# A change to a kernel

A Trainium2 kernel in raw Bass. Each change is traced through the code before it is run; then its result is given, and at the end why.

## The inputs

The reference program's inputs, by name, type and shape:

~~~text
L0_attn_x: float32 [2, 1024, 256]
L0_attn_Wq: float32 [256, 256]
L0_attn_bq: float32 [256]
L0_attn_Wk: float32 [256, 64]
L0_attn_bk: float32 [64]
L0_attn_Wv: float32 [256, 64]
L0_attn_bv: float32 [64]
L0_attn_Wo: float32 [256, 256]
L0_attn_bo: float32 [256]
L0_ffn_w_gate: int8 [256, 1024]
L0_ffn_w_up: int8 [256, 1024]
L0_ffn_w_down: int8 [1024, 256]
L0_ffn_s_gate: float32 [1024]
L0_ffn_s_up: float32 [1024]
L0_ffn_s_down: float32 [256]
L1_attn_Wq: float32 [256, 2048]
L1_attn_Wk: float32 [256, 2048]
L1_attn_Wv: float32 [256, 2048]
L1_attn_Wa: float32 [256, 16]
L1_attn_ba: float32 [16]
L1_attn_Wb: float32 [256, 16]
L1_attn_bb: float32 [16]
L1_attn_Wg: float32 [256, 2048]
L1_attn_Wo: float32 [2048, 256]
L1_attn_conv_q_w: float32 [2048, 1, 4]
L1_attn_conv_q_b: float32 [2048]
L1_attn_conv_k_w: float32 [2048, 1, 4]
L1_attn_conv_k_b: float32 [2048]
L1_attn_conv_v_w: float32 [2048, 1, 4]
L1_attn_conv_v_b: float32 [2048]
L1_attn_ln_w: float32 [128]
L1_attn_ln_b: float32 [128]
L1_ffn_up_weight: float32 [1024, 256]
L1_ffn_down_weight: float32 [256, 1024]
L1_ffn_up_scale: float32 [1024]
L1_ffn_down_scale: float32 [256]
L1_ffn_output_scale: float32 [1]
~~~

## The kernel

This version passes the check below. Parts that the changes do not touch are left out, as marked.

~~~python
from contextlib import ExitStack, contextmanager
import numpy as np
import concourse.bass as bass
from concourse import mybir
F32 = mybir.dt.float32
F32R = mybir.dt.float32r
BF16 = mybir.dt.bfloat16
ALU = mybir.AluOpType
ACT = mybir.ActivationFunctionType
AX = mybir.AxisListType
B, T, E = 2, 1024, 256
P = 128
NT = B * T // P
TB = T // P
KE = E // P
# ... lines 16 to 19 left out
HALF = 512
# ... lines 21 to 23 left out
    before = nc.snapshot_sems()
# ... lines 25 to 33 left out
def load_and_project(nc, ps, x_tok, cst, dram, w, later):
    with phase(nc) as ctx:
        sb = lambda n, s, d=F32: ctx.enter_context(nc.sbuf_tensor(n, s, d))
        sem = lambda n: nc.alloc_semaphore(n)
# ... lines 38 to 134 left out
        def _(act):
            for g in range(0, NG, 2):
                k, t4 = g % KE, g // KE
                act.wait_ge(transposed, g + 1)
                nc.scalar.activation(xT[:, k, t4 * HALF:(t4 + 1) * HALF], ps[:, g % 2, :], ACT.Copy).then_inc(xT_done_act, 1)
            for m, (kind, c, n) in enumerate(jobs):
# ... lines 141 to 144 left out
                nc.scalar.activation(parts[0:r, m % 2, 0], rot[0:r, m % 2], ACT.Copy).then_inc(high, 1)
                act.wait_ge(high_left, m + 1)
                nc.scalar.activation(parts[0:r, m % 2, 1], rest[0:r, m % 2], ACT.Copy).then_inc(mid, 1)
        @block.vector
        def _(dve):
            for g in range(1, NG, 2):
                k, t4 = g % KE, g // KE
                dve.wait_ge(transposed, g + 1)
                nc.vector.tensor_copy(xT[:, k, t4 * HALF:(t4 + 1) * HALF], ps[:, g % 2, :]).then_inc(xT_done_dve, 1)
# ... lines 154 to 160 left out
            def split(m):
                r = rows[jobs[m][0]]
                dve.wait_ge(high, m + 1)
                nc.vector.tensor_tensor(rest[0:r, m % 2], rot[0:r, m % 2], parts[0:r, m % 2, 0], ALU.subtract).then_inc(high_left, 1)
            def split_low(m):
                r = rows[jobs[m][0]]
                dve.wait_ge(mid, m + 1)
                nc.vector.tensor_tensor(parts[0:r, m % 2, 2], rest[0:r, m % 2], parts[0:r, m % 2, 1],
                                        ALU.subtract).then_inc(low, 1)
# ... lines 170 to 229 left out
def attention(nc, ps, yT, cst, dram):
    with phase(nc) as ctx:
        sb = lambda n, s, d=F32: ctx.enter_context(nc.sbuf_tensor(f"a_{n}", s, d))
        two = lambda n, s, d=F32: [sb(f"{n}{p}", s, d) for p in range(2)]
# ... lines 234 to 238 left out
        SEM = {}
        def sem(name, count, start=0):
            SEM[name] = (nc.alloc_semaphore("a_" + name), count, start)
# ... lines 242 to 249 left out
        qk_in = [nc.alloc_semaphore(f"a_qk_in{p}") for p in range(NB)]
        row_in = [[nc.alloc_semaphore(f"a_row_in{p}{r}") for r in range(2)] for p in range(2)]
        moved, y_in = nc.alloc_semaphore("a_moved"), nc.alloc_semaphore("a_y_in")
        den_in, rec_done, rec_out, rden_in, scaled = (nc.alloc_semaphore(f"a_{n}") for n in ("den_in", "rec_done", "rec_out", "rden_in", "scaled"))
# ... lines 254 to 259 left out
        S1, ST, O = 0, 4, 7
        QK_IN, ROW_IN, MOVED = 16 * 4 * len(Q_RUNS), 16 * 3, 16 * G
        PLACE = {}
        flat = lambda v: v.rearrange("p a b -> p (a b)")
        class Engine:
# ... lines 265 to 277 left out
            def walk(self, name, do):
                order = [(t[0], t.split(".")[1], [int(i) for i in t.split(".")[2:]]) for t in ATT_ORDER[name].split()]
                age = {"A": 0, "B": 1, "C": 2, "D": 3}
                for stage in range(UNITS + 3):
                    for part, step, args in order:
                        if 0 <= stage - age[part] < UNITS:
                            do[step](stage - age[part], *args)
        inc = lambda ins, name: ins.then_inc(SEM[name][0], 1)
        @block.sync
        def _(sp):
            E_ = Engine(sp)
            W = E_.wait
            def load(n):
# ... lines 291 to 294 left out
                for part, (first, count) in enumerate(Q_RUNS):
                    for r in range(2):
# ... lines 297 to 300 left out
                        sp.dma_start(k[p][s, :], bass.AP(src.tensor, src.offset, [[0, count], [TOK, D], [1, T]])).then_inc(qk_in[p], 16)
# ... lines 302 to 312 left out
            def y_load(n):
                if n % 4 == 3:
                    sp.wait_ge(moved, MOVED * (n + 1))
                    y = dram["y"][(n - 3) * G:(n + 1) * G]
                    sp.dma_start(den[:], bass.AP(y.tensor, y.offset + D * T, [[(D + 1) * T, 4 * G], [P, TB], [1, P]])).then_inc(den_in, 16)
                    b, half = n // HKV, n % HKV // 4
                    sp.dma_start(yT[:, half, b * T:(b + 1) * T], y[:, 0:D, :]).then_inc(y_in, 16)
# ... lines 320 to 323 left out
            def rec_load(n):
                if n % 4 == 3:
# ... lines 326 to 329 left out
                    sp.dma_start(rden[:], bass.AP(r.tensor, r.offset, [[T, 4 * G], [0, D], [1, T]])).then_inc(rden_in, 16)
# ... lines 331 to 334 left out
        def _(pool):
            E_ = Engine(pool)
            W = E_.wait
# ... lines 338 to 370 left out
        def _(pe):
            E_ = Engine(pe)
            W = E_.wait
            def scores(n, x):
# ... lines 375 to 378 left out
                bank = PLACE["s1", n, x] = S1 + 2 * E_.slot("S1", 2, ("max", n, x + 1))
# ... lines 380 to 391 left out
            def turn(n):
                W("nm", n, 1)
                bank = PLACE["turn", n] = S1 + 2 * E_.slot("S1", 2, ("nmT", n, 1))
                inc(nc.tensor.transpose(ps[0:G * TB, bank, 0:P], mx[n % 2][:, 0].rearrange("p g i -> p (g i)"), ident[:]), "turned")
            def weights(n, x):
# ... lines 397 to 400 left out
                bank = PLACE["st", n, x] = ST + E_.slot("ST", 3, ("exp", n, x + 1))
# ... lines 402 to 420 left out
        def _(act):
            E_ = Engine(act)
            W = E_.wait
# ... lines 424 to 438 left out
        def _(dve):
            E_ = Engine(dve)
            W = E_.wait
            def maxima(n, x):
# ... lines 443 to 446 left out
                bank = PLACE["s1", n, x]
# ... lines 448 to 467 left out
class Norm:
    def __init__(self, nc, ctx, name, x_tok, cst):
        sb = lambda n, s, d=F32: ctx.enter_context(nc.sbuf_tensor(f"{name}_{n}", s, d))
        sem = lambda n: nc.alloc_semaphore(f"{name}_{n}")
# ... lines 472 to 475 left out
        self.stats, self.eps_in, self.rstd, self.done = sem("stats"), sem("eps_in"), sem("rstd"), sem("normed")
# ... lines 477 to 488 left out
    def statistics(self, dve, n, summed=None):
# ... lines 490 to 492 left out
        if n >= 1:
            dve.wait_ge(self.stats, n)
# ... lines 495 to 501 left out
        ins.then_inc(self.stats, 1)
    def inverse_root(self, pool, n):
        nc = self.nc
        pool.wait_ge(self.stats, n + 1)
# ... lines 506 to 515 left out
def pair_view(ps, bank):
    return ps[:, bank:bank + 2, :].rearrange("p b (h c) -> p (b h) c", c=E)
def output_projection(nc, ps, x_tok, yT, cst, w):
    with phase(nc) as ctx:
        sb = lambda n, s, d=F32: ctx.enter_context(nc.sbuf_tensor(n, s, d))
        sem = lambda n: nc.alloc_semaphore(n)
        wo, bo = sb("o_wo", [P, KE, E]), sb("o_bo", [P, E])
        w_in, biased = sem("o_w_in"), sem("o_biased")
        projected, freed = sem("o_projected"), sem("o_freed")
        norm = Norm(nc, ctx, "o", x_tok, cst)
        block = ctx.enter_context(nc.Block())
        @block.sync
        def _(sp):
            sp.dma_start(wo[:], w["wo"].rearrange("(k p) n -> p k n", p=P)).then_inc(w_in, 16)
            sp.dma_start(bo[:], w["bo"].partition_broadcast(P)).then_inc(w_in, 16)
        @block.tensor
        def _(pe):
            pe.wait_ge(w_in, 32)
            for n in range(BLK):
                if n >= 2:
                    pe.wait_ge(freed, n - 1)
                for a in range(BT):
                    for k in range(KE):
                        last = nc.tensor.matmul(ps[:, 2 + 2 * (n % 2) + a // 2, (a % 2) * E:(a % 2 + 1) * E],
                                                yT[:, k, (n * BT + a) * P:(n * BT + a + 1) * P], wo[:, k, :], start=(k == 0), stop=(k == KE - 1))
                last.then_inc(projected, 1)
        @block.gpsimd
        def _(pool):
            pool.wait_ge(w_in, 32)
            for n in range(BLK):
                nc.gpsimd.tensor_tensor(x_tok[:, n * BT:(n + 1) * BT, :], x_tok[:, n * BT:(n + 1) * BT, :],
                                        bo[:].unsqueeze(1).to_broadcast([P, BT, E]), ALU.add).then_inc(biased, 1)
            for n in range(BLK):
                norm.inverse_root(pool, n)
        @block.vector
        def _(dve):
            for n in range(BLK):
                dve.wait_ge(biased, n + 1)
                dve.wait_ge(projected, n + 1)
                norm.residual(dve, n, pair_view(ps, 2 + 2 * (n % 2)), None, freed)
                norm.statistics(dve, n, freed)
                if n >= 1:
                    norm.normalise(dve, n - 1)
            norm.normalise(dve, BLK - 1)
# ... lines 560 to 562 left out
class Weights:
    def __init__(self, nc, ctx, t, w):
        sb = lambda n, s, d=F32: ctx.enter_context(nc.sbuf_tensor(f"{t}_{n}", s, d))
        self.t, self.w, self.n_up = t, w, w["up"].shape[0]
        self.arrived, self.count = ctx.enter_context(nc.semaphore(f"{t}_w_in")), 0
        pack = 1 if w["up"].dtype == F32 else 4
        self.raw_up, self.raw_down = sb("raw_up", [P, self.n_up, KE, FF // pack], w["up"].dtype), sb("raw_down", [P, NC, E // pack], w["up"].dtype)
        as_stored = (lambda v: v[:]) if pack == 1 else (lambda v: v[:].bitcast(mybir.dt.int8))
        self.up, self.down = as_stored(self.raw_up), as_stored(self.raw_down)
        self.up_scale, self.down_scale, self.out_scale = sb("up_scale", [P, self.n_up, NC]), sb("down_scale", [P, E]), sb("out_scale", [P, 1])
# ... lines 573 to 582 left out
def feed_forward(nc, ps, x_tok, cst, w, gated, out=None):
    t, NU = w.t, w.n_up
    with phase(nc) as ctx:
        sb = lambda n, s, d=F32: ctx.enter_context(nc.sbuf_tensor(f"{t}_{n}", s, d))
        sem = lambda n: nc.alloc_semaphore(f"{t}_{n}")
        xp = sb("xp", [P, 2, 2, KE, HALF], F32R)
        wu, wd = sb("wu", [P, NU, KE, FF], F32R), sb("wd", [P, NC, E], F32R)
        h1 = sb("h1", [P, 2, HALF])
        h = sb("h", [P, DEEP, HALF])
        hp = sb("hp", [P, 2, 2, NC, HALF], F32R)
# ... lines 593 to 598 left out
        norm = Norm(nc, ctx, t, x_tok, cst)
        ident = cst["ident"]
        block = ctx.enter_context(nc.Block())
        D0 = 3 if gated else 4
        UP, DOWN = 2, 6
        @block.sync
        def _(sp):
            if out is not None:
                for n in range(BLK):
                    sp.wait_ge(norm.done, n + 1)
# ... lines 609 to 611 left out
        def _(pe):
# ... lines 613 to 619 left out
            def down(n, a):
# ... lines 621 to 625 left out
                for c in range(NC):
                    for i in range(2):
                        last = nc.tensor.matmul(ps[:, DOWN + a // 2, (a % 2) * E:(a % 2 + 1) * E], hp[:, n % 2, i, c, a * P:(a + 1) * P],
# ... lines 629 to 653 left out
        def _(act):
            act.wait_ge(w.arrived, w.count)
            if gated:
                for s in range(NU):
                    nc.scalar.activation(wu[:, s], w.up[:, s], ACT.Copy).then_inc(cast, 1)
            def high_x(n):
                for k in range(KE):
# ... lines 661 to 663 left out
                    nc.scalar.activation(xp[:, n % 2, 0, k, :], ps[:, k, :], ACT.Copy).then_inc(x_high, 1)
            def high(m):
# ... lines 666 to 669 left out
                nc.scalar.activation(hp[:, n % 2, 0, c, :], h[:, m % DEEP], ACT.Copy).then_inc(h_high, 1)
            high_x(0)
            if gated:
                nc.scalar.activation(wd[:], w.down, ACT.Copy).then_inc(cast_d, 1)
            for n in range(BLK):
                for c in range(NC):
                    m = n * NC + c
                    act.wait_ge(uped, m + 1)
                    if gated:
# ... lines 679 to 691 left out
        def _(pool):
            for n in range(BLK):
                norm.inverse_root(pool, n)
        @block.vector
        def _(dve):
            dve.wait_ge(w.arrived, w.count)
            fl = lambda v: v.rearrange("p a b -> p (a b)")
            if not gated:
# ... lines 700 to 703 left out
                nc.vector.scalar_tensor_tensor(fl(wu[:, 0]), fl(w.up[:, 0]), 0.0, plain(fl(wu[:, 0])), ALU.is_gt, ALU.subtract).then_inc(cast, 1)
            def low_x(n):
                for k in range(KE):
                    dve.wait_ge(x_high, KE * n + k + 1)
                    nc.vector.tensor_tensor(xp[:, n % 2, 1, k, :], ps[:, k, :], plain(xp[:, n % 2, 0, k, :]), ALU.subtract).then_inc(x_low, 1)
            def close(n):
                dve.wait_ge(downed, n + 1)
                norm.residual(dve, n, pair_view(ps, DOWN), w.down_scale[:], freed)
            def low(m):
                n, c = m // NC, m % NC
                dve.wait_ge(h_high, m + 1)
                nc.vector.tensor_tensor(hp[:, n % 2, 1, c, :], h[:, m % DEEP], plain(hp[:, n % 2, 0, c, :]), ALU.subtract).then_inc(h_low, 1)
            low_x(0)
            if not gated:
                dve.wait_ge(neg, 2)
                nc.vector.scalar_tensor_tensor(fl(wd[:]), fl(w.down), 0.0, plain(fl(wd[:])), ALU.is_gt, ALU.subtract).then_inc(cast_d, 1)
                dve.wait_ge(folded, 1)
            for n in range(BLK):
                for c in range(NC):
                    m = n * NC + c
                    if gated:
# ... lines 725 to 733 left out
                    for b in range(BLK):
                        if m == NC * (b + 1) + D0 + BT:
                            close(b)
                        if m == NC * (b + 1) + D0 + BT + 1:
                            norm.statistics(dve, b, freed)
                        if m == NC * (b + 1) + D0 + BT + 2:
                            norm.normalise(dve, b)
# ... lines 741 to 743 left out
            norm.statistics(dve, BLK - 2, freed)
            norm.normalise(dve, BLK - 2)
            close(BLK - 1)
            norm.statistics(dve, BLK - 1, freed)
            norm.normalise(dve, BLK - 1)
# ... lines 749 to 756 left out
def delta_inputs(g):
# ... lines 758 to 766 left out
    return {
        "dw": w.transpose(3, 2, 1, 0, 4), "dpar": par, "wab": np.concatenate([g["L1_attn_Wa"], g["L1_attn_Wb"]], 1),
        "bab": np.concatenate([g["L1_attn_ba"], g["L1_attn_bb"]]), "ln": np.stack([g["L1_attn_ln_w"], g["L1_attn_ln_b"]], 1),
        "wo1": g["L1_attn_Wo"],
# ... lines 771 to 775 left out
def delta_scalars(nc, ps, x_tok, xp, sc, cst, a, alpha_rows, g_rows):
    with phase(nc) as ctx:
        sb = lambda n, s, d=F32: ctx.enter_context(nc.sbuf_tensor(f"e_{n}", s, d))
        sem = lambda n: nc.alloc_semaphore(f"e_{n}")
# ... lines 780 to 796 left out
        spot = lambda t, g: t[:, g % KE, g // KE * HALF:(g // KE + 1) * HALF]
# ... lines 798 to 807 left out
        def _(pool):
            nc.gpsimd.memset(ones[:], 1.0).then_inc(ones_made, 1)
            for g in range(NG):
                pool.wait_ge(high, g + 1)
                pool.wait_ge(whole, g + 1)
                nc.gpsimd.tensor_tensor(spot(xp[:, 1], g), spot(xT, g), spot(xp[:, 0], g).bitcast(F32), ALU.subtract).then_inc(left, 1)
# ... lines 814 to 842 left out
        def _(act):
            for g in range(NG):
# ... lines 845 to 847 left out
                nc.scalar.activation(spot(xp[:, 0], g), ps[:, g % 2, :], ACT.Copy).then_inc(high, 1)
# ... lines 849 to 853 left out
            for i, n in enumerate((1, 0, 2, 3)):
# ... lines 855 to 857 left out
        def _(dve):
# ... lines 859 to 884 left out
            for b in range(B):
                nc.vector.scalar_tensor_tensor(lau[:, b], by_batch(z[:, :, 0:H])[:, b], 0.0, by_batch(ln1[:])[:, b],
                                               ALU.min, ALU.subtract).then_inc(las, 1)
# ... lines 888 to 899 left out
ORDER = {
    "PE": """
        O.w.5 S.v_turn.1 O.qs.5 O.s.5 S.z.2.1 S.y.3.0 O.ks.6 X.o_turn.0 O.pw.5 O.w.6 S.y.3.1 X.o_turn.1 S.z.3.0 S.z.3.1 O.qs.6 O.pw.6 L.proj.2.0.0
        O.s.6 L.proj.2.0.1 S.y64 O.ks.7 O.qs.7 L.proj.2.1.0 L.proj.2.1.1 X.out.0 O.w.7 S.z64 X.out.1 O.pw.7 S.k_turn.1 S.y128 O.gate.1.0 O.gate.1.1
        S.z128 L.pair.0 L.pair.1 S.w.0 L.pair.2 S.s.0 L.pair.3 S.pw.0 E.proj.0.0.0 E.proj.0.0.1 E.proj.0.1.0 S.ks.1 X.out.2 S.w.1 X.out.3 S.qs.1
        S.s.1 S.pw.1 E.proj.0.1.1 S.ks.2 L.k_turn.0 S.gate.0.0 S.w.2 S.qs.2 L.y.0.0 L.y.0.1 S.s.2 S.gate.0.1 S.pw.2 S.ks.3 L.z.0.0 S.qs.3 L.v_turn.0
        S.w.3 L.y.1.0 L.z.0.1 S.s.3 S.pw.3 L.z.1.0 E.proj.1.0.0 E.proj.1.0.1 S.ks.4 L.y.1.1 L.y.2.0 S.w.4 E.proj.1.1.0 S.qs.4 S.s.4 E.proj.1.1.1
        L.z.1.1 L.z.2.0 S.ks.5 L.y.2.1 S.pw.4""",
# ... lines 908 to 921 stand in the diff
        sb = lambda n, s, d=F32: ctx.enter_context(nc.sbuf_tensor(f"d_{n}", s, d))
        two = lambda n, s, d=F32: [sb(f"{n}{p}", s, d) for p in range(2)]
        SEM = {}
        def sem(name, count, start=0):
            SEM[name] = (nc.alloc_semaphore("d_" + name), count, start)
        ident = cst["ident"]
# ... lines 928 to 934 stand in the diff
        kq = two("kq", [P, TB, 2, P])
        gate = two("gate", [P, T])
        abc, dec, gb = sb("abc", [P, TB, W1]), sb("dec", [P, TB, W1]), sb("gb", [P, TB, P])
        ap = two("ap", [P, TB, 2, P])
        ktok, vtok = two("ktok", [P, TB, P]), two("vtok", [P, TB, P])
        ad, am = sb("ad", [P, TB, QB]), sb("am", [P, len(LEVELS), TB, QB])
        tp, ttp, ym = (sb(n, [P, TB, QB]) for n in ("tp", "ttp", "ym"))
        tn = sb("tn", [64, TB, 64])
        y2 = sb("y2", [P, TB, 64])
        tt = two("tt", [P, TB, P])
# ... lines 945 to 956 stand in the diff
                ("z2", 1, 0), ("ks", 7, 0), ("w", 8, 0), ("pw", 8, 16), ("s", 7, 0),
                ("o_turned", 2, 4), ("outp", 4, 8),
                ("tap", 6, 0), ("graw", 2, 0), ("silu", 3, 0), ("v_tok", 2, 0), ("ad", 4, 0), ("ym", 9, 0), ("diag", 6, 0), ("off64", 3, 0), ("y2_out", 1, 0),
# ... lines 960 to 966 stand in the diff
        block = ctx.enter_context(nc.Block())
        PROJ, RING, INV, KS, QS = 0, 2, 4, 6, 7
        LV = 2 * len(LEVELS)
        NQ = P // QB
        BANK = {}
        class Engine:
# ... lines 973 to 975 left out
            def wait(self, name, n, k):
                s, count, start = SEM[name]
                self.eng.wait_ge(s, n * count + k + start)
            def walk(self, name, do):
                order = [(t[0], t.split(".")[1], [int(i) for i in t.split(".")[2:]]) for t in ORDER[name].split()]
                age = {"E": 0, "L": 1, "S": 2, "O": 3, "X": 4}
                for stage in range(HUNITS + 4):
                    for part, step, args in order:
                        if 0 <= stage - age[part] < HUNITS:
                            do[step](stage - age[part], *args)
        inc = lambda ins, name: ins.then_inc(SEM[name][0], 1)
        @block.sync
        def _(sp):
            E_ = Engine(sp)
            W = E_.wait
            for dst, name in ((low, "c_low"), (first, "c_first"), (eye, "c_eye"), (ln, "ln")):
                sp.dma_start(dst[:], a[name]).then_inc(c_in, 16)
            def fetch_w(h):
                sp.dma_start(wr[:].rearrange("p k i d -> p (k i d)"), a["dw"][h].rearrange("p k i d -> p (k i d)")).then_inc(wr_in, 16)
# ... lines 995 to 1001 stand in the diff
                sp.dma_start(gb[:], g_rows[u * TB:(u + 1) * TB, :].partition_broadcast(P)).then_inc(gb_in, 16)
            fetch_w(0)
# ... lines 1004 to 1019 stand in the diff
                h = n // 2 + 2
                if n % 2 == 0 and h < HUNITS // B:
                    sp.wait_ge(w_split, 2 * h)
                    fetch_w(h)
                    W("conv", n + 1, 9)
                    fetch_par(h)
        @block.gpsimd
        def _(pool):
# ... lines 1028 to 1033 stand in the diff
                inc(nc.gpsimd.tensor_copy(ss[p][:], sc[:, n]), "ss")
                W("ss", n, 1)
                if n >= 1:
                    W("ap", n - 1, TB // 2)
                inc(nc.gpsimd.tensor_tensor(dec[:, :, 1:], ident[:].unsqueeze(1).to_broadcast([P, TB, P]),
                                            ss[p][:, S_BETA, :].unsqueeze(2).to_broadcast([P, TB, P]), ALU.mult), "eyeb")
            def halve(g):
                pool.wait_ge(wr_in, 16 * (g + 1))
                nc.gpsimd.tensor_copy(wh[g % 2][:], wr[:]).then_inc(w_split, 1)
                pool.wait_ge(w_split, 2 * g + 1)
                nc.gpsimd.tensor_tensor(wl[g % 2][:], wr[:], wh[g % 2][:].bitcast(F32), ALU.subtract).then_inc(w_split, 1)
            def split(n):
                if n % 2 == 0 or n == HUNITS - 1:
                    return
# ... lines 1048 to 1053 stand in the diff
                q = kq[n % 2][:, :, 1, :]
                inc(nc.gpsimd.tensor_tensor(q, q, gb[:], ALU.mult), "qg")
            def blocks(n):
                if n >= 1:
                    W("off128", n - 1, 1)
# ... lines 1059 to 1065 left out
            def stats(n):
# ... lines 1067 to 1074 left out
                inc(nc.gpsimd.tensor_tensor(nm[:], zero[:], mr[:], ALU.subtract), "nm")
# ... lines 1076 to 1078 left out
            nc.gpsimd.memset(tn[:], 0.0).then_inc(c_made, 1)
            nc.gpsimd.memset(dec[:, :, 0:1], 0.0).then_inc(c_made, 1)
            nc.gpsimd.memset(eps[:], EPS * KK).then_inc(c_made, 1)
            nc.gpsimd.memset(zero[:], 0.0).then_inc(c_made, 1)
            pool.wait_ge(c_in, 64)
# ... lines 1084 to 1090 stand in the diff
            W = E_.wait
            pe.sem_inc(SEM["pw"][0], 2 * TB)
            pe.sem_inc(SEM["o_turned"][0], 4)
            pe.sem_inc(SEM["outp"][0], 8)
            def ring(n, step, reader):
                i = len(E_.ring)
                if i >= 2:
                    W(*E_.ring[i - 2])
                E_.ring.append(reader)
                BANK[(n,) + step] = RING + i % 2
                return RING + i % 2
            def products(bank, n, i, h, k):
                g = n // 2 % 2
                x = lambda part: xp[:, part, k, n % 2 * T + h * HALF:n % 2 * T + (h + 1) * HALF]
                for j, (wp, part) in enumerate(((wh, 0), (wh, 1), (wl, 0))):
                    last = nc.tensor.matmul(ps[:, bank, :], wp[g][:, k, i, :], x(part), start=(k == 0 and j == 0), stop=(k == KE - 1 and j == 2))
# ... lines 1107 to 1124 left out
            def pair(n, m):
                bank = ring(n, ("pair", m), ("ap", n, m + 1))
                if m == 0:
                    W("silu", n, 2)
                for i in range(2):
                    kqc = kq[n % 2][:, 2 * m + i]
                    last = nc.tensor.matmul(ps[:, bank, 2 * i * P:2 * (i + 1) * P], kqc[:, 0, :], kqc.rearrange("p i t -> p (i t)"), start=True, stop=True)
                inc(last, "pair")
            def k_turn(n, j):
                bank = ring(n, ("k_turn", j), ("k_tok", n, j + 1))
                W("silu", n, 1)
                for c in range(4):
                    last = nc.tensor.transpose(ps[:, bank, c * P:(c + 1) * P], kq[n % 2][:, 4 * j + c, 0, :], ident[:])
                inc(last, "k_turned")
            def v_turn(n, j):
                bank = ring(n, ("v_turn", j), ("v_tok", n, j + 1))
                W("silu", n, 3)
                for c in range(4):
                    last = nc.tensor.transpose(ps[:, bank, c * P:(c + 1) * P], acc[2][:, (4 * j + c) * P:(4 * j + c + 1) * P], ident[:])
                inc(last, "v_turned")
            def packed(h, lhs, rhs):
                for c in range(h * TB // 2, (h + 1) * TB // 2):
                    for q in range(NQ):
                        r = slice(q * QB, (q + 1) * QB)
# ... lines 1149 to 1160 left out
            def y64(n):
# ... lines 1162 to 1167 left out
            def z64(n):
# ... lines 1169 to 1175 left out
            def y128(n):
                W("off64", n, 3)
                W("diag", n, 6)
# ... lines 1179 to 1189 left out
            def qs(n, c):
                W("o", n, c)
                if c == 1:
                    W("qg", n, 1)
                W("state", n, c)
                nc.tensor.matmul(ps[:, QS, 0:P], kq[n % 2][:, c, 1, :], state[:], start=True, stop=False)
            def w_(n, c):
                if c == 0:
                    W("v_tok", n, 2)
                    W("off128", n, 1)
                    W("diag", n, 6)
# ... lines 1201 to 1210 left out
            def pw(n, c):
# ... lines 1212 to 1214 left out
                inc(nc.tensor.matmul(ps[:, QS, 0:P], ap[n % 2][:, c, 1, :], w_sb[:], start=(c == 0), stop=True), "pw")
            def o_turn(n, j):
                bank = ring(n, ("o_turn", j), ("affine", n, j + 1))
                W("normed", n, j + 1)
                for c in range(4):
                    last = nc.tensor.transpose(ps[:, bank, c * P:(c + 1) * P], o_sb[n % 2][:, 4 * j + c, :], ident[:])
                inc(last, "o_turned")
            def out(n, q):
# ... lines 1223 to 1233 stand in the diff
                           "y128": y128, "z128": z128, "ks": ks, "qs": qs, "w": w_, "s": s_, "pw": pw, "o_turn": o_turn, "out": out})
        @block.scalar
        def _(act):
            E_ = Engine(act)
# ... lines 1238 to 1243 stand in the diff
                if i == 0 and h == 0:
                    act.wait_ge(par_in[p], 16 * (n // 4 + 1))
                if h == 0 and n >= 1:
                    if i < 2:
                        W("silu", n - 1, i + 1)
# ... lines 1249 to 1251 left out
                inc(nc.scalar.activation(acc[i][:, h * HALF:(h + 1) * HALF], ps[:, PROJ + h, :], ACT.Identity, bias=par[p][:, 12 + i:13 + i],
                                         scale=par[p][:, 4 * i + 3:4 * i + 4]), "tap")
            def gate_(n, h):
                W("gproj", n, h + 1)
                W("gated", n - 2, 2)
                inc(nc.scalar.activation(gate[n % 2][:, h * HALF:(h + 1) * HALF], ps[:, BANK[n, "gate", h], :], ACT.Tanh, scale=0.5), "graw")
            def silu(n, i):
                W("conv", n, 3 * i + 3)
                if i == 0:
                    W("pw", n - 2, TB)
# ... lines 1262 to 1265 left out
                inc(nc.scalar.activation(dst, src, ACT.Silu), "silu")
            def v_turn(n, j):
                W("v_turned", n, j + 1)
                W("pw", n - 2, TB)
                inc(nc.scalar.activation(vtok[n % 2][:, 4 * j:4 * j + 4, :].rearrange("p c d -> p (c d)"), ps[:, BANK[n, "v_turn", j], :], ACT.Copy), "v_tok")
            def blocks(n):
# ... lines 1272 to 1274 left out
                for q in range(NQ):
                    r = slice(q * QB, (q + 1) * QB)
                    inc(nc.scalar.activation(ad[r], ap[n % 2][r, :, 0, r], ACT.Copy), "ad")
            def y(n, l, h):
                cs = slice(h * TB // 2, (h + 1) * TB // 2)
                W("y", n, 2 * l + h + 1)
                inc(nc.scalar.activation(ym[:, cs], half_of(h), ACT.Copy), "ym")
            def y64(n):
                W("y", n, LV + 1)
                inc(nc.scalar.activation(ym[:], ps[:, INV, 0:TB * QB].rearrange("p (c t) -> p c t", t=QB), ACT.Copy), "ym")
            def y128(n):
                W("y2", n, 1)
                inc(nc.scalar.activation(y2[64:P], ps[64:P, INV, :].rearrange("p (c t) -> p c t", t=64), ACT.Copy), "y2_out")
            def diag(n):
                W("ttp", n, LV)
                W("pw", n - 2, TB)
                if n >= 1:
                    W("y2", n - 1, 1)
                for q in range(2):
                    r = slice(q * QB, (q + 1) * QB)
                    inc(nc.scalar.activation(tn[r, :, r], tp[r], ACT.Copy), "diag")
                for q in range(NQ):
                    r = slice(q * QB, (q + 1) * QB)
                    inc(nc.scalar.activation(tt[n % 2][r, :, r], ttp[r], ACT.Copy), "diag")
            def z64(n):
                W("z", n, LV + 1)
                v = ps[:, INV, 0:TB * QB].rearrange("p (c t) -> p c t", t=QB)
                inc(nc.scalar.activation(tn[QB:64, :, 0:QB], v[QB:64], ACT.Copy, scale=-1.0), "off64")
                for s in (0, 64):
                    inc(nc.scalar.activation(tt[n % 2][s:s + QB, :, s + QB:s + 64], v[s:s + QB], ACT.Copy, scale=-1.0), "off64")
            def z128(n):
                W("z2", n, 1)
                inc(nc.scalar.activation(tt[n % 2][0:64, :, 64:P], ps[0:64, INV, :].rearrange("p (c t) -> p c t", t=64), ACT.Copy, scale=-1.0), "off128")
            def w_(n, c):
                W("w", n, c + 1)
                inc(nc.scalar.activation(w_sb[:], ps[:, KS, 0:P], ACT.Copy), "w_out")
            def pw(n, c):
                W("pw", n, c + 1)
                if c == 0:
                    W("o_turned", n - 2, 2)
                inc(nc.scalar.activation(o_sb[n % 2][:, c, :], ps[:, QS, 0:P], ACT.Copy), "o")
            def norm(n, j):
                W("nm", n, 1)
                for c in range(4 * j, 4 * j + 4):
                    ins = nc.scalar.activation(o_sb[n % 2][:, c, :], o_sb[n % 2][:, c, :], ACT.Identity, bias=nm[:, c:c + 1], scale=rs[:, c:c + 1])
# ... lines 1320 to 1332 stand in the diff
            W = E_.wait
            dve.sem_inc(SEM["gated"][0], 4)
            dve.sem_inc(SEM["added"][0], 8)
            nc.vector.memset(ps[:, INV, :], 0.0).then_inc(c_made, 1)
            half_of = lambda h: ps[:, INV + h, h * TB // 2 * QB:(h + 1) * TB // 2 * QB].rearrange("p (c t) -> p c t", t=QB)
            taps = ps[:, PROJ:PROJ + 2, :].rearrange("p a b -> p (a b)")
            def conv(n, i, m):
                d, j, p = m + 1, 2 - m, n // 2 % 2
                if m == 0:
                    W("tap", n, 2 * i + 2)
                else:
                    W("conv", n, 3 * i + m)
                inc(nc.vector.scalar_tensor_tensor(acc[i][:, d:T], taps[:, 0:T - d], par[p][:, 4 * i + j:4 * i + j + 1],
                                                   acc[i][:, d:T], ALU.mult, ALU.add), "conv")
# ... lines 1347 to 1367 left out
            def z(n, l, h):
                cs = slice(h * TB // 2, (h + 1) * TB // 2)
                W("z", n, 2 * l + h + 1)
                inc(nc.vector.tensor_tensor(tp[:, cs], tp[:, cs], half_of(h), ALU.subtract), "tp")
# ... lines 1372 to 1384 left out
            def pw(n, c):
                W("o", n, c + 1)
                inc(nc.vector.bn_stats(st6[:, n % 2, c, :], o_sb[n % 2][:, c, :]), "stats")
            def stats(n):
                W("stats", n, TB)
# ... lines 1390 to 1393 left out
            def o_turn(n, j):
                W("affine", n, j + 1)
                c = slice(j * HALF, (j + 1) * HALF)
                inc(nc.vector.scalar_tensor_tensor(o_g[n % 2][:, c], gate[n % 2][:, c], 1.0, o_g[n % 2][:, c], ALU.add, ALU.mult), "gated")
            def out(n, q):
                t = n % 2 * TB + 2 * q
                xs = x_tok[:, t:t + 2, :]
                W("outp", n, q + 1)
                W("added", n - 2, q + 1)
                inc(nc.vector.tensor_tensor(xs, xs, ps[:, BANK[n, "out", q], :].rearrange("p (i c) -> p i c", c=E), ALU.add), "added")
            dve.wait_ge(c_made, 9)
            dve.wait_ge(c_in, 64)
            E_.walk("DVE", {"conv": conv, "decay": decay, "pair": pair, "k_turn": k_turn, "first": first_, "z": z,
                            "ks": ks, "s": s_, "pw": pw, "stats": stats, "o_turn": o_turn, "out": out})
def closing_norm(nc, x_tok, cst, later):
    with phase(nc) as ctx:
        norm = Norm(nc, ctx, "w", x_tok, cst)
# ... lines 1411 to 1415 left out
        def _(pool):
            for n in range(BLK):
                norm.inverse_root(pool, n)
        @block.vector
        def _(dve):
            for n in range(BLK):
                norm.statistics(dve, n)
                if n >= 1:
                    norm.normalise(dve, n - 1)
            norm.normalise(dve, BLK - 1)
def delta_layer(nc, ps, x_tok, cst, a):
    with ExitStack() as ctx:
        sb = lambda n, s, d=F32: ctx.enter_context(nc.sbuf_tensor(n, s, d))
# ... lines 1429 to 1433 left out
def constants():
    rows, cols = np.arange(P)[:, None], np.arange(P)[None, :]
    pos = np.arange(1, T + 1, dtype=np.float32)[None, :]
# ... lines 1437 to 1448 left out
def build(nc, a, out):
    ctx = ExitStack()
    with ctx:
        sb = lambda n, s, d=F32: ctx.enter_context(nc.sbuf_tensor(n, s, d))
        ps = ctx.enter_context(nc.psum_tensor("ps", [P, 8, HALF], F32))
        x_tok = sb("x_tok", [P, NT, E])
        cst = {"ident": sb("ident", [P, P]), "pow_half": sb("pow_half", [P, 8]), "above": sb("above", [P, P]),
               "upto": sb("upto", [P, P]), "below": sb("below", [P, P])}
        scratch = {"x": a["x"].rearrange("(n p) c -> n p c", p=P),
                   "q": nc.dram_tensor("scratch_q", [3 * D, HQ, TOK], BF16).ap(),
                   "k": nc.dram_tensor("scratch_k", [3, HKV * D, TOK], BF16).ap(),
                   "y": nc.dram_tensor("scratch_y", [UNITS * G, D + 1, T], F32).ap(), "rec": nc.dram_tensor("scratch_rec", [UNITS * G, T], F32).ap()}
        o = out.rearrange("(n p) c -> n p c", p=P)
        cst["in"], cst["in_n"] = ctx.enter_context(nc.semaphore("c_in")), 96
# ... lines 1463 to 1465 left out
        with ExitStack() as layer:
            for name, shape, kind in (("step", [P, P + P // 2], BF16), ("hidden", [P, 2, P], BF16),
                                      ("step_in", [P, P + P // 2], F32), ("hidden_in", [P, 2, P], F32)):
                cst[name] = layer.enter_context(nc.sbuf_tensor(name, shape, kind))
            with nc.Block() as block:
                @block.sync
                def _(sp):
                    for n, name in enumerate(("ident", "above", "upto", "below", "step_in", "hidden_in")):
# ... lines 1474 to 1482 left out
            cst["v_aug"] = layer.enter_context(nc.sbuf_tensor("v_aug", [P, NT, HKV, VW], F32))
            for name, shape in (("q", [P, 2, T]), ("k", [P, T])):
                cst[name] = [layer.enter_context(nc.sbuf_tensor(f"{name}_{p}", shape, BF16)) for p in range(4)]
# ... lines 1486 to 1490 left out
            output_projection(nc, ps, x_tok, yT, cst, {"wo": a["wo"], "bo": a["bo"]})
# ... lines 1492 to 1497 left out
        feed_forward(nc, ps, x_tok, cst, w1, False, out=o)
def laid_out(inp):
# ... lines 1500 to 1502 left out
    a = {
        "x": g["L0_attn_x"].reshape(TOK, E),
        "wq2": np.stack([wq, wq[:, swap(HQ * D)]], 1), "bq2": np.stack([bq, bq[swap(HQ * D)]]).reshape(2, KE, P).transpose(2, 0, 1),
        "wk2": np.stack([wk, wk[:, swap(HKV * D)]], 1), "bk2": np.stack([bk, bk[swap(HKV * D)]]).T,
        "wv": g["L0_attn_Wv"], "bv": g["L0_attn_bv"], "wo": g["L0_attn_Wo"], "bo": g["L0_attn_bo"],
        "f0_up": np.stack([g["L0_ffn_w_gate"], g["L0_ffn_w_up"]]).view(np.int32), "f0_down": np.ascontiguousarray(g["L0_ffn_w_down"]).view(np.int32),
        "f0_us": np.stack([g["L0_ffn_s_gate"], g["L0_ffn_s_up"]]).reshape(2, -1, P).transpose(2, 0, 1), "f0_ds": g["L0_ffn_s_down"],
        "f1_up": g["L1_ffn_up_weight"].T[None], "f1_down": g["L1_ffn_down_weight"].T, "f1_us": g["L1_ffn_up_scale"].reshape(1, -1, P).transpose(2, 0, 1),
# ... lines 1511 to 1515 left out
def kernel(**inputs):
# ... lines 1517 to 1521 left out
    out = nc.dram_tensor("out", (TOK, E), F32, kind="ExternalOutput").ap()
    build(nc, aps, out)
    r = run_bass_kernel_spmd(nc, [arrays], core_ids=[0])
    return r.results[0]["out"].reshape(B, T, E)
~~~

## The check

Each version is built for the chip and then run in the instruction-level simulator with its race detector on. The run must end, and the outputs must be finite and agree with the reference within bounds. A version can fail by a data race, a semaphore race, a deadlock, NaN or inf, wrong values, a read of memory that it has not written, or a refusal by the build. The simulator fills memory that was never written with NaN and refuses most reads of bytes that still belong to an earlier tile. The race detector takes semaphore waits and drains, with what follows from them, as order. Queue order serves between TensorE's matmuls and transposes, except in the row-tile case below; on another engine it does not order a compute instruction's write after an earlier compute instruction's read, whatever the distance. It also counts as data races, when nothing orders them, two engines on one PSUM bank and 32-partition quadrant, reads included; two matmuls from different row tiles of one tiling mode into one bank and quadrant; and two Pool instructions in which different Q7 cores both read or both write the same 16 partitions, the cores being counted from each operand's start partition. A wait on an engine's compute instruction covers its earlier compute instructions. Most reads of SBUF or PSUM bytes last written under another tensor's name are refused, padding included.

## Change 1, to the kernel above

~~~diff
--- before.py
+++ after.py
@@ -908,14 +908,14 @@
     "ACT": """
         O.y128 S.silu.1 X.gate.1 O.z128 O.w.0 O.pw.0 S.blocks O.w.1 S.silu.2 L.tap.0.0 L.tap.0.1 O.pw.1 O.w.2 S.y.0.0 S.y.0.1 O.pw.2 O.w.3 S.y.1.0
         X.norm.0 S.v_turn.0 O.pw.3 S.y.1.1 O.w.4 S.y.2.0 O.gate.0 L.tap.1.0 L.tap.1.1 S.y.2.1 O.pw.4 O.w.5 S.v_turn.1 X.norm.1 S.y.3.0 O.pw.5 O.w.6
-        S.y.3.1 X.o_turn.0 X.o_turn.1 O.pw.6 S.diag S.y64 L.tap.2.0 L.tap.2.1 O.w.7 S.z64 L.silu.0 O.pw.7""",
+        S.y.3.1 X.o_turn.0 X.o_turn.1 O.pw.6 S.diag S.y64 L.tap.2.0 L.tap.2.1 O.w.7 S.z64 L.silu.0 O.pw.7 X.og.0 X.og.1""",
     "DVE": """
         L.conv.0.1 O.ks.3 S.z.0.0 L.conv.0.2 O.pw.1 S.z.0.1 O.pw.2 O.s.3 S.z.1.0 O.ks.4 O.s.4 O.pw.3 S.z.1.1 O.ks.5 L.conv.1.0 S.z.2.0 O.s.5 S.z.2.1
         O.ks.6 L.conv.1.1 L.conv.1.2 S.z.3.0 S.z.3.1 O.s.6 X.o_turn.0 O.pw.4 O.ks.7 O.pw.5 X.o_turn.1 X.out.0 L.conv.2.0 X.out.1 L.conv.2.1
         S.k_turn.1 L.decay L.pair.0 L.pair.1 L.conv.2.2 L.pair.2 L.pair.3 S.s.0 S.ks.1 O.pw.6 O.pw.7 O.stats X.out.2 S.s.1 X.out.3 L.first S.ks.2
         L.k_turn.0 E.conv.0.0 S.pw.0 S.s.2""",
     "POOL": """
-        O.qg S.scalars S.split S.blocks X.stats""",
+        O.qg S.scalars S.split S.blocks X.stats X.wo X.og.0 X.og.1""",
 }
 def delta_heads(nc, ps, x_tok, xp, sc, cst, a, alpha_rows, g_rows):
     with phase(nc) as ctx:
@@ -928,7 +928,7 @@
         low, first, eye = sb("low", [P, len(LEVELS), QB]), sb("first", [P, QB]), sb("eye", [P, QB])
         ln, ln2 = sb("ln", [P, 2]), sb("ln2", [P, 2])
         wr, wh, wl = sb("wr", [P, KE, 4, DK]), two("wh", [P, KE, 4, DK], F32R), two("wl", [P, KE, 4, DK], F32R)
-        wo = two("wo", [P, E])
+        wo, wo_h, wo_l = sb("wo", [P, E]), two("wo_h", [P, E], F32R), two("wo_l", [P, E], F32R)
         par = two("par", [P, 16])
         ss = two("ss", [P, NS, TB])
         acc = [sb(f"acc{i}", [P, T]) for i in range(3)]
@@ -945,12 +945,13 @@
         state, r_sb, w_sb = sb("state", [P, P]), sb("r_sb", [P, P]), sb("w_sb", [P, P])
         o_sb = two("o_sb", [P, TB, P])
         o_g = two("o_g", [P, T])
+        og_h, og_l = sb("og_h", [P, T], F32R), sb("og_l", [P, T], F32R)
         st6, mv = sb("st6", [P, 2, TB, 6]), sb("mv", [P, TB, 2])
         eps, zero, ve, rs, mr, nm = (sb(n, [P, TB]) for n in ("eps", "zero", "ve", "rs", "mr", "nm"))
         c_in, c_made = nc.alloc_semaphore("d_c_in"), nc.alloc_semaphore("d_c_made")
         wr_in, w_split = nc.alloc_semaphore("d_wr_in"), nc.alloc_semaphore("d_w_split")
         par_in = [nc.alloc_semaphore(f"d_par_in{p}") for p in range(2)]
-        wo_in = [nc.alloc_semaphore(f"d_wo_in{p}") for p in range(2)]
+        wo_in, wo_split = nc.alloc_semaphore("d_wo_in"), nc.alloc_semaphore("d_wo_split")
         al_in, gb_in = nc.alloc_semaphore("d_al_in"), nc.alloc_semaphore("d_gb_in")
         for name, count, start in (
                 ("proj", 6, 0), ("gproj", 2, 0), ("pair", 4, 0), ("k_turned", 2, 0), ("v_turned", 2, 0), ("y", 9, 0), ("z", 9, 0), ("y2", 1, 0),
@@ -960,7 +961,7 @@
                 ("off128", 1, 0), ("w_out", 8, 0), ("o", 8, 1), ("normed", 2, 2), ("affine", 2, 0),
                 ("conv", 9, 0), ("dec", 1, 0), ("ap", 4, 0), ("k_tok", 2, 0), ("tp", 9, 0), ("ttp", 8, 0),
                 ("r", 7, 0), ("state", 7, 0), ("stats", 8, 0), ("mv", 1, 0),
-                ("gated", 2, 4), ("added", 4, 8),
+                ("gated", 2, 4), ("og_h", 2, 2), ("og_l", 2, 4), ("added", 4, 8),
                 ("ss", 1, 0), ("eyeb", 1, 0), ("qg", 1, 0), ("t0", 1, 0), ("ttp0", 1, 0), ("am", 1, 0),
                 ("ve", 1, 0), ("rs", 1, 0), ("mr", 1, 0), ("nm", 1, 1)):
             sem(name, count, start)
@@ -995,7 +996,7 @@
             def fetch_par(h):
                 sp.dma_start(par[h % 2][:], a["dpar"][h]).then_inc(par_in[h % 2], 16)
             def fetch_wo(h):
-                sp.dma_start(wo[h % 2][:], a["wo1"].rearrange("(h p) n -> h p n", p=P)[h]).then_inc(wo_in[h % 2], 16)
+                sp.dma_start(wo[:], a["wo1"].rearrange("(h p) n -> h p n", p=P)[h]).then_inc(wo_in, 16)
             def fetch_alpha(u):
                 sp.dma_start(abc[:, :, 1:], alpha_rows[u * TB:(u + 1) * TB, :].partition_broadcast(P)).then_inc(al_in, 16)
             def fetch_g(u):
@@ -1004,16 +1005,15 @@
             fetch_par(0)
             fetch_alpha(0)
             fetch_g(0)
-            for h in range(2):
-                fetch_wo(h)
+            fetch_wo(0)
             fetch_par(1)
             sp.wait_ge(w_split, 2)
             fetch_w(1)
             for n in range(HUNITS - 1):
                 W("dec", n, 1)
                 fetch_alpha(n + 1)
-                if n >= 3 and n % 2 == 1:
-                    W("outp", n - 2, 4)
+                if n % 2 == 1:
+                    sp.wait_ge(wo_split, n + 1)
                     fetch_wo((n + 1) // 2)
                 W("qg", n, 1)
                 fetch_g(n + 1)
@@ -1028,6 +1028,7 @@
             E_ = Engine(pool)
             W = E_.wait
             pool.sem_inc(SEM["nm"][0], 1)
+            pool.sem_inc(SEM["og_l"][0], 4)
             def scalars(n):
                 p = n % 2
                 W("pw", n - 2, TB)
@@ -1048,6 +1049,21 @@
                 if n >= 3:
                     W("gproj", n - 2, 2)
                 halve((n + 1) // 2)
+            def wo_(n):
+                if n % 2:
+                    return
+                g = n // 2
+                pool.wait_ge(wo_in, 16 * (g + 1))
+                if n >= 4:
+                    W("outp", n - 3, 4)
+                nc.gpsimd.tensor_copy(wo_h[g % 2][:], wo[:]).then_inc(wo_split, 1)
+                pool.wait_ge(wo_split, 2 * g + 1)
+                nc.gpsimd.tensor_tensor(wo_l[g % 2][:], wo[:], wo_h[g % 2][:].bitcast(F32), ALU.subtract).then_inc(wo_split, 1)
+            def og(n, j):
+                c = slice(j * HALF, (j + 1) * HALF)
+                W("og_h", n, j + 1)
+                W("outp", n - 1, 2 * j + 2)
+                inc(nc.gpsimd.tensor_tensor(og_l[:, c], o_g[n % 2][:, c], og_h[:, c].bitcast(F32), ALU.subtract), "og_l")
             def qg(n):
                 pool.wait_ge(gb_in, 16 * (n + 1))
                 W("pair", n, TB // 2)
@@ -1084,7 +1100,7 @@
             nc.gpsimd.tensor_scalar(ln2[:], ln[:], 0.5, None, ALU.mult).then_inc(c_made, 1)
             pool.wait_ge(c_made, 9)
             halve(0)
-            E_.walk("POOL", {"scalars": scalars, "split": split, "qg": qg, "blocks": blocks, "stats": stats})
+            E_.walk("POOL", {"scalars": scalars, "split": split, "qg": qg, "blocks": blocks, "stats": stats, "wo": wo_, "og": og})
         @block.tensor
         def _(pe):
             E_ = Engine(pe)
@@ -1223,11 +1239,12 @@
                 bank = ring(n, ("out", q), ("added", n, q + 1))
                 g = n // 2 % 2
                 if q == 0:
-                    pe.wait_ge(wo_in[g], 16 * (n // 4 + 1))
-                W("gated", n, q // 2 + 1)
+                    pe.wait_ge(wo_split, 2 * (n // 2) + 2)
+                W("og_l", n, q // 2 + 1)
                 for t in range(2):
-                    last = nc.tensor.matmul(ps[:, bank, t * E:(t + 1) * E], o_g[n % 2][:, (2 * q + t) * P:(2 * q + t + 1) * P], wo[g][:],
-                                            start=True, stop=True)
+                    c = slice((2 * q + t) * P, (2 * q + t + 1) * P)
+                    for i, (o, wp) in enumerate(((og_h, wo_h), (og_h, wo_l), (og_l, wo_h))):
+                        last = nc.tensor.matmul(ps[:, bank, t * E:(t + 1) * E], o[:, c], wp[g][:], start=(i == 0), stop=(i == 2))
                 inc(last, "outp")
             pe.wait_ge(c_made, 9)
             E_.walk("PE", {"proj": proj, "gate": gate_, "pair": pair, "k_turn": k_turn, "v_turn": v_turn, "y": y, "z": z, "y64": y64, "z64": z64,
@@ -1238,6 +1255,7 @@
             W = E_.wait
             act.sem_inc(SEM["o"][0], 1)
             act.sem_inc(SEM["normed"][0], 2)
+            act.sem_inc(SEM["og_h"][0], 2)
             half_of = lambda h: ps[:, INV + h, h * TB // 2 * QB:(h + 1) * TB // 2 * QB].rearrange("p (c t) -> p c t", t=QB)
             def tap(n, i, h):
                 p = n // 2 % 2
@@ -1320,13 +1338,18 @@
                 inc(ins, "normed")
             def o_turn(n, j):
                 W("o_turned", n, j + 1)
-                W("outp", n - 2, 2 * j + 2)
+                W("og_l", n - 2, j + 1)
                 inc(nc.scalar.activation(o_g[n % 2][:, j * HALF:(j + 1) * HALF], ps[:, BANK[n, "o_turn", j], :], ACT.Identity, bias=ln2[:, 1:2],
                                          scale=ln2[:, 0:1]), "affine")
+            def og(n, j):
+                c = slice(j * HALF, (j + 1) * HALF)
+                W("gated", n, j + 1)
+                W("outp", n - 1, 2 * j + 2)
+                inc(nc.scalar.activation(og_h[:, c], o_g[n % 2][:, c], ACT.Copy), "og_h")
             nc.scalar.preload_act_table(ACT.Silu)
             act.wait_ge(c_made, 9)
             E_.walk("ACT", {"tap": tap, "gate": gate_, "silu": silu, "v_turn": v_turn, "blocks": blocks, "y": y, "y64": y64, "y128": y128, "diag": diag, "z64": z64, "z128": z128,
-                            "w": w_, "pw": pw, "norm": norm, "o_turn": o_turn})
+                            "w": w_, "pw": pw, "norm": norm, "o_turn": o_turn, "og": og})
         @block.vector
         def _(dve):
             E_ = Engine(dve)
~~~

### Trace

**Step 1. The hunks in order.**
- `ORDER`: ACT ends each stage with `X.og.0 X.og.1`; POOL ends with `X.wo X.og.0 X.og.1`. The PE and DVE strings are untouched.
- Buffers: `wo` becomes one [P, E] F32 tile, with pairs `wo_h`, `wo_l` in F32R; `og_h`, `og_l` are single [P, T] F32R tiles.
- Semaphores: one `wo_in`, a new `wo_split`; `og_h` (count 2, start 2) and `og_l` (count 2, start 4).
- SP: `fetch_wo` targets the single `wo`; refetch waits on `wo_split`.
- Pool: `og_l` pre-incremented by 4; new `wo_` and `og`.
- PE: `out` waits on `wo_split` and `og_l`, and runs three matmuls per slice.
- ACT: `og_h` pre-incremented by 2; `o_turn` waits on `og_l`; new `og`.

**Step 2. Weights: semaphore values.** `wo_(0)` waits `wo_in` >= 16, copies to `wo_h[0]` (`wo_split` 1), waits for 1, subtracts (2). SP at n = 1 waits for `wo_split` >= 2 and fetches head 1 into `wo`; both readers of the old bytes have finished by then. `wo_(2)` waits `wo_in` >= 32 and leaves 4. At n = 4 the buffer `wo_h[0]` is reused, and `W("outp", n - 3, 4)` names unit 1, the last unit of head 0. PE `out(0, 0)` waits `wo_split` >= 2, `out(2, 0)` waits >= 4. The counts agree, and one transfer at a time uses `wo_in`, since each refetch follows the earlier one's use.

**Step 3. Does the new SP wait stall the other fetches?** SP n = 1 now stops before `fetch_g(2)` and the next `fetch_alpha(3)` until Pool's `wo_(0)` at stage 4. Pool reaches it after `O.qg` of unit 1, whose `gb_in` >= 32 comes from `fetch_g(1)` at SP n = 0, and after `S.scalars`, `S.split` and `S.blocks` of unit 2 and `X.stats` of unit 0. `fetch_alpha(2)` is issued before the wait in n = 1. Some waits of `blocks` and `stats` are left out, so this place stays open; no cycle shows in the printed lines.

**Step 4. The split itself.** ACT `og` writes `og_h` by a Copy into F32R and Pool reads it back with `.bitcast(F32)`; Pool touches only SBUF here, and the Trainium skill's ban on GpSimd with PSUM is not met. First trip: `og(0, 0)` on ACT waits `gated` at 0*2 + 1 + 4 = 5, one real DVE increment past the start. It waits `outp` at -1*4 + 2 + 8 = 6, below the initial 8. The inc takes `og_h` from 2 to 3. Pool `og(0, 0)` waits `og_h` at 0*2 + 1 + 2 = 3 and then lifts `og_l` from 4 to 5. PE `out(0, 0)` waits `og_l` at 0*2 + 1 + 4 = 5. So the chain for PE's first `out` is DVE, ACT `X.og.0`, Pool `X.og.0`, with no slack from the start values.

**Step 5. Reuse of the single `og_h`, `og_l`.** For unit 1, j = 0, both writers wait `outp` at 0*4 + 2 + 8 = 10, which is the two `out` calls of unit 0 that read the first half. For j = 1 the wait is 12, covering the other half. `o_g[n % 2]` is rewritten by ACT `o_turn(n, j)` after `W("og_l", n - 2, j + 1)`, and Pool's subtraction is ordered after ACT's own read through `og_h`. No race is visible in these buffers.

**Step 6. Where does ACT's new step stand against PE's?** `walk` runs a part of age a for unit stage - a. `X` has age 4 and `O` age 3. At stage 4, `X` is unit 0 and `O` is unit 1.

PE at stage 4, from the unchanged string: `... O.pw.6 L.proj.2.0.0 ... L.proj.2.1.1 X.out.0 O.w.7 S.z64 X.out.1 O.pw.7 ...`. PE therefore issues `out(0, 0)` before `w_(1, 7)`.

ACT at stage 4: `... L.tap.2.0 L.tap.2.1 O.w.7 S.z64 L.silu.0 O.pw.7 X.og.0 X.og.1`. ACT issues `w_(1, 7)` before `og(0, 0)`.

ACT's `w_` begins with `W("w", n, c + 1)`, here `w` >= 1*8 + 8 + 0 = 16.

**Step 7. Can `w` reach 16 without PE passing `X.out.0`?** The entry `("w", 8, 0)` gives eight increments a unit, start 0. For unit 1 PE issues `S.w.0` to `S.w.4` at stage 3 and `O.w.5`, `O.w.6`, `O.w.7` at stage 4. The increment line of `w_` on PE is left out, but the count of 8 against c = 0..7 fixes one each; before `X.out.0` the semaphore stands at 15. The sixteenth comes from the `O.w.7` directly after `X.out.0`.

**Step 8. The cycle.** PE stands at `W("og_l", 0, 1)`, needing 5 and seeing 4. Pool stands at `W("og_h", 0, 1)`, needing 3 and seeing 2. ACT stands at `W("w", 1, 8)`, needing 16 and seeing 15, with `og(0, 0)` still behind it. Each stream is executed in order, and the wait on PE holds the later `w_(1, 7)` behind it. The Trainium skill's TensorE page lets only LDWEIGHTS be pulled ahead, while matmuls stay in program order, and ScalarE's queue is strict FIFO, so neither reordering opens the loop.

Does another path raise `og_l`? Only Pool's `og` and the initial `sem_inc(..., 4)` do. Does another path raise `og_h`? Only ACT's `og` and the initial 2. Before the change `out` waited on `gated`, which DVE raised at `X.o_turn.0` after ACT's mid-stage `X.o_turn.0`; that never required ACT's `O.w.7`. The cycle is new.

**Step 9. Remaining places.** `out` writes one bank slice with three matmuls, start on the first and stop on the last, and finishes t = 0 before t = 1, so no open group is cleared. Both operands are F32R. New SBUF is about 7 KiB a partition net (+8 KiB of tiles, -1 KiB for `wo`); the total cannot be formed from the printed lines.

**Step 10. Weighing.** The space total and the left-out waits are unknowns, but the cycle among PE, ACT and Pool holds on every schedule and is met at stage 4, before any output of this layer. The forecast is a deadlock.

Verdict before the run: it deadlocks (chance of passing: 3 in 100).

### Result

The version deadlocked.

~~~text
DeadlockException: Deadlock detected!
simulate(): machine quiescent with 44 timeline(s) still parked — deadlock:
  core 0 I-10498: parked on SemWait { wait: SyncWait { sync_type: semaphore, id: 158, ant_name: Some("d_qg"), wait_mode: sem_ge_imm, wait_value: Some(3), wait_reg: None }, receive_overhead_ns: 0 }
  core 0 I-10764: parked on SemWait { wait: SyncWait { sync_type: semaphore, id: 153, ant_name: Some("d_og_h"), wait_mode: sem_ge_imm, wait_value: Some(3), wait_reg: None }, receive_overhead_ns: 8 }
  core 0 I-13244: parked on SemWait { wait: SyncWait { sync_type: semaphore, id: 154, ant_name: Some("d_og_l"), wait_mode: sem_ge_imm, wait_value: Some(5), wait_reg: None }, receive_overhead_ns: 29 }
[cut]
~~~

## Trying a fix

Step 8 found it: Pool's `d_og_h` wait for 3 and PE's `d_og_l` wait for 5 are the message's second and third lines; `d_qg` at 3 awaits Pool's later `qg(2)`. The fault is ACT's placement, so the patch puts `X.og.0 X.og.1` before `O.w.7`.

~~~diff
--- before.py
+++ after.py
@@ -909,5 +909,5 @@
         O.y128 S.silu.1 X.gate.1 O.z128 O.w.0 O.pw.0 S.blocks O.w.1 S.silu.2 L.tap.0.0 L.tap.0.1 O.pw.1 O.w.2 S.y.0.0 S.y.0.1 O.pw.2 O.w.3 S.y.1.0
         X.norm.0 S.v_turn.0 O.pw.3 S.y.1.1 O.w.4 S.y.2.0 O.gate.0 L.tap.1.0 L.tap.1.1 S.y.2.1 O.pw.4 O.w.5 S.v_turn.1 X.norm.1 S.y.3.0 O.pw.5 O.w.6
-        S.y.3.1 X.o_turn.0 X.o_turn.1 O.pw.6 S.diag S.y64 L.tap.2.0 L.tap.2.1 O.w.7 S.z64 L.silu.0 O.pw.7 X.og.0 X.og.1""",
+        S.y.3.1 X.o_turn.0 X.o_turn.1 O.pw.6 S.diag S.y64 L.tap.2.0 L.tap.2.1 X.og.0 X.og.1 O.w.7 S.z64 L.silu.0 O.pw.7""",
     "DVE": """
         L.conv.0.1 O.ks.3 S.z.0.0 L.conv.0.2 O.pw.1 S.z.0.1 O.pw.2 O.s.3 S.z.1.0 O.ks.4 O.s.4 O.pw.3 S.z.1.1 O.ks.5 L.conv.1.0 S.z.2.0 O.s.5 S.z.2.1
~~~

Both ACT copies now need only DVE's two `o_turn` steps, which precede DVE's `X.out.0`; their inputs come from PE steps before `X.out.0`. Pool can then raise `og_l` to 5 and 6 and go on to `qg(2)`. No count or buffer changes. The remaining risk is a left-out wait of `ks`, `tap` or Pool's `blocks`, or a race that the deadlock hid; the printed waits show none, so passing is likely. Chance of passing: 88 in 100.

The patched version passed the check.

The run confirms that moving ACT's `X.og.0 X.og.1` ahead of `O.w.7` cures the deadlock; the split stays whole, and the patched version was not run on a chip. ACT now does `O.w.7` to `O.pw.7` only after both of DVE's `o_turn` steps. The first of them had to come earlier in any case, since PE issues its `O.w.7` behind `X.out.0`; only the wait for the second is new. "Both ACT copies now need only DVE's two `o_turn` steps" is false: `og` also waits for `W("outp", n - 1, 2 * j + 2)`, met in the stage before.

## Why change 1 failed

Each engine meets its semaphore waits in issue order, so a wait holds back everything behind it in its `ORDER` string. `walk` issues the steps in the string's order. In the first kernel `out` waited on `gated`, fed by ACT's earlier `X.o_turn`, so nothing behind ACT's `O.w.7` stood between PE and its data. These waits are in the program, so a chip would hang too.

The trace in hindsight. Steps 6 to 8 decided it, by stage and unit arithmetic.

Step 9 is false: "about 7 KiB a partition net (+8 KiB of tiles, -1 KiB for `wo`)". The pairs `wo_h` and `wo_l` add 2 KiB each, `og_h` and `og_l` 4 KiB each, so the net is 12 - 1 = 11 KiB. The build reached the simulator, so space was no fault.

Step 3's open doubt about SP and `wo_split` is settled: Pool was parked in `og`, which its string places after `X.wo`, and the patched version ran to the end with the SP waits unchanged. Step 7 took the increment of `w` from the count 8, because PE's line is left out. The printed message lines show Pool and PE parked but not ACT; ACT's part rests on steps 6 and 7 and on the patch, which changed only ACT's order and passed.

To carry over. When a change sends a consumer's wait through steps newly added on other engines, place each added step in its engine's order and check that nothing ahead of it waits, directly or through another engine, for work that the consumer's engine issues after that wait.
